# A change to a kernel

A Trainium2 kernel in raw Bass. Each change is traced through the code before it is run; then its result is given, and at the end why.

## The inputs

From the reference program:

~~~python
kernel_name = 'mk_xattn_ffn_d1_seqx_r8_78fb73'
~~~

The reference program's inputs, by name, type and shape:

~~~text
x: float32 [4, 256, 256]
itok_BxS_13_99985: int32 [4, 256]
ctx_2048: float32 [4, 256, 256]
L0_ffn_gate_w: float32 [1024, 256]
L0_ffn_gate_b: float32 [1024]
L0_ffn_val_w: float32 [1024, 256]
L0_ffn_val_b: float32 [1024]
L0_ffn_out_w: float32 [256, 1024]
L0_ffn_out_b: float32 [256]
~~~

## The kernel

This version passes the check below.

~~~python
from contextlib import ExitStack
import numpy as np
import concourse.bass as bass
from concourse import mybir
ALU = mybir.AluOpType
ACT = mybir.ActivationFunctionType
AXIS_X = mybir.AxisListType.X
F32 = mybir.dt.float32
F32R = mybir.dt.float32r
BF16 = mybir.dt.bfloat16
I32 = mybir.dt.int32
P = 128
TOKENS, D = 1024, 256
E, F = 4, 256
HIDDEN = 4 * D
VOCAB = 12500
PER_EXPERT = VOCAB // E
TILES = TOKENS // P
GROUPS = 2
GT = TILES // GROUPS
GN = GT * P
KD = D // P
KH = HIDDEN // P
FB = F // P
UNITS = GROUPS * E * FB
GU = E * FB
RING = 4
POOL_LO = (3, 4, 5, 6, 7, 9, 11, 12)
WARM_UP = 14
AHEAD = 3
BC = 2 * HIDDEN // P
QCOLS = D + P
CH = HIDDEN // 512
EPS = 1e-5
CLIP = 1e-5
QMAX = 127.0
ROUND = 12582912.0
def unit(n):
    return n // GU, n % GU // FB, n % FB
def build(nc, x, ids, ctx_t, gate_t, val_t, out_t, gate_b, val_b, out_b, eye, out):
    with ExitStack() as stack:
        def sb(name, shape, dt):
            return stack.enter_context(nc.sbuf_tensor(name, shape, dt))
        def sem(name):
            return stack.enter_context(nc.semaphore(name))
        x_sb = sb("x_sb", [P, TILES, D], F32)
        ids_sb = sb("ids_sb", [P, TOKENS], I32)
        ident = sb("ident", [P, P], F32)
        ident_bf = sb("ident_bf", [P, P], BF16)
        ones = sb("ones", [P, P], F32)
        ctx_sb = sb("ctx_sb", [P, E, KD, F], F32)
        ctx_hi = sb("ctx_hi", [P, E, KD, F], F32R)
        ctx_lo = sb("ctx_lo", [P, E, KD, F], F32R)
        ge = sb("ge", [P, E - 1, TOKENS], BF16)
        mask = sb("mask", [P, E - 1, TOKENS], BF16)
        minus_half = sb("minus_half", [P, GT], F32)
        stats = sb("stats", [P, TILES, 6], F32)
        mean_var = sb("mean_var", [P, TILES, 2], F32)
        var_eps = sb("var_eps", [P, TILES], F32)
        rstd = sb("rstd", [P, TILES], F32)
        shift = sb("shift", [P, TILES], F32)
        shift2 = sb("shift2", [P, TILES], F32)
        h = sb("h", [P, TILES, D], F32)
        ht_hi = sb("ht_hi", [P, KD, TOKENS], F32R)
        ht_lo = sb("ht_lo", [P, KD, TOKENS], F32R)
        gu = sb("gu", [P, RING, GN], F32)
        gu_hi = sb("gu_hi", [P, RING, GN], F32R)
        gu_lo = sb("gu_lo", [P, RING, GN], F32R)
        w_sb = sb("w_sb", [P, 3, 2048], F32)
        w_abs = sb("w_abs", [P, 1024], BF16)
        w_sum = sb("w_sum", [P, 3, 2], F32)
        w_all = sb("w_all", [P, 3], F32)
        gamma = sb("gamma", [P, 3], F32)
        half = sb("half", [P, 3], F32)
        round_up = sb("round_up", [P, 1], F32)
        neg_half = sb("neg_half", [P, 3], F32)
        inv_gamma = sb("inv_gamma", [P, 3], F32)
        side = sb("side", [P, 2, 2048], BF16)
        w_q = sb("w_q", [P, 3, 2048], BF16)
        bias_sb = sb("bias_sb", [P, BC], F32)
        bias_n = sb("bias_n", [P, BC], F32)
        bias_r = sb("bias_r", [P, BC], F32)
        bias_r2 = sb("bias_r2", [P, BC], F32)
        bias_part = sb("bias_part", [P, 3, BC], BF16)
        bias_rows = sb("bias_rows", [P, 2 * HIDDEN], BF16)
        out_b_sb = sb("out_b_sb", [P, D], F32)
        x1 = sb("x1", [P, TILES, D], F32)
        x1b = sb("x1b", [P, TILES, D], F32)
        stats2 = sb("stats2", [P, TILES, 6], F32)
        mean_var2 = sb("mean_var2", [P, TILES, 2], F32)
        var_eps2 = sb("var_eps2", [P, TILES], F32)
        rstd2 = sb("rstd2", [P, TILES], F32)
        h2 = h
        h2_max = sb("h2_max", [P, TILES], F32)
        step_x = sb("step_x", [P, TILES], F32)
        scale_x = sb("scale_x", [P, TILES], F32)
        scale_r = sb("scale_r", [P, TILES], F32)
        scale_r2 = sb("scale_r2", [P, TILES], F32)
        deq = sb("deq", [P, TILES, 2], F32)
        q_ext = sb("q_ext", [P, TILES, QCOLS], BF16)
        qt = sb("qt", [P, TILES, KD + 1, P], BF16)
        gate_act = sb("gate_act", [P, 2, HIDDEN], F32)
        hid = sb("hid", [P, 2, HIDDEN], F32)
        hid_max = sb("hid_max", [P, TILES], F32)
        step_h = sb("step_h", [P, TILES], F32)
        scale_h = sb("scale_h", [P, TILES], F32)
        deq_out = sb("deq_out", [P, TILES], F32)
        hid_q = sb("hid_q", [P, 2, HIDDEN], BF16)
        hid_t = sb("hid_t", [P, 2, KH, P], BF16)
        result = x_sb
        bank = [stack.enter_context(nc.psum_tensor(f"bank{i}", [P, 512], F32)) for i in range(8)]
        y_ps = [bank[j // 2][:, j % 2 * D:(j % 2 + 1) * D] for j in range(GT)]
        p_ps = [bank[2 + i][:, :] for i in range(RING)]
        gv_ps = [bank[2 + i][:, :] for i in range(4)]
        hidt_ps = [bank[i][:, :].bitcast(BF16).rearrange("p (k t) -> p k t", k=KH) for i in range(2)]
        last_hidt_ps = [bank[1 + i][:, 0:256].bitcast(BF16).rearrange("p (k t) -> p k t", k=KH // 2) for i in range(2)]
        ht_ps = [[bank[6][:, :], bank[7][:, :]], [bank[6][:, :], bank[6][:, :]]]
        qt_ps = [bank[6 + i][:, 0:QCOLS].bitcast(BF16).rearrange("p (j c) -> p j c", j=2) for i in range(2)]
        o_ps = bank[6][:, 0:D]
        total_ps = [bank[7][:, 2 * i:2 * i + 2] for i in range(3)]
        x_in = [sem(f"x_in{i}") for i in range(3)]
        ids_in = sem("ids_in")
        eye_in = sem("eye_in")
        ctx_in = [sem(f"ctx_in{e}") for e in range(E)]
        w_in = [sem(f"w_in{i}") for i in range(3)]
        bias_in = sem("bias_in")
        out_b_in = sem("out_b_in")
        consts = sem("consts")
        ident_made = sem("ident_made")
        ge_made = sem("ge_made")
        mask0_made = sem("mask0_made")
        mask_made = sem("mask_made")
        shift_made = sem("shift_made")
        shift2_made = sem("shift2_made")
        deq_out_made = sem("deq_out_made")
        ln_chain = sem("ln_chain")
        var_ready = sem("var_ready")
        rstd_made = sem("rstd_made")
        h_made = sem("h_made")
        ht_done = sem("ht_done")
        ht_hi_made = sem("ht_hi_made")
        ht_lo_made = sem("ht_lo_made")
        ctx_hi_made = sem("ctx_hi_made")
        ctx_lo_made = [sem(f"ctx_lo_made{e}") for e in range(E)]
        p_done = sem("p_done")
        silu_made = sem("silu_made")
        silu_masked_made = sem("silu_masked_made")
        gu_made = sem("gu_made")
        gu_hi_made = sem("gu_hi_made")
        gu_lo_made = {False: sem("gu_lo_made_by_vector"), True: sem("gu_lo_made_by_gpsimd")}
        y_done = sem("y_done")
        abs_summed = [sem(f"abs_summed{i}") for i in range(3)]
        w_total = sem("w_total")
        gamma_chain = sem("gamma_chain")
        gamma_made = sem("gamma_made")
        side_made = sem("side_made")
        w_q_made = sem("w_q_made")
        bias_scaled = sem("bias_scaled")
        bias_chain = sem("bias_chain")
        bias_parts = sem("bias_parts")
        bias_placed = sem("bias_placed")
        x1_made = sem("x1_made")
        x1b_made = sem("x1b_made")
        var2_ready = sem("var2_ready")
        rstd2_made = sem("rstd2_made")
        h2_made = sem("h2_made")
        scale_chain = sem("scale_chain")
        scale_x_made = sem("scale_x_made")
        coef_chain = sem("coef_chain")
        deq_made = sem("deq_made")
        coef_made = sem("coef_made")
        h2_rounded = sem("h2_rounded")
        q_made = sem("q_made")
        qt_done = sem("qt_done")
        qt_made = sem("qt_made")
        gv_done = sem("gv_done")
        gate_made = sem("gate_made")
        hid_made = sem("hid_made")
        hid_chain = sem("hid_chain")
        scale_h_made = sem("scale_h_made")
        hid_rounded = sem("hid_rounded")
        hid_q_made = sem("hid_q_made")
        hidt_done = sem("hidt_done")
        hidt_made = sem("hidt_made")
        o_done = sem("o_done")
        scaled_made = sem("scaled_made")
        result_made = sem("result_made")
        last_rounded = sem("last_rounded")
        last_q_made = sem("last_q_made")
        last_hidt_done = sem("last_hidt_done")
        last_hidt_made = [sem(f"last_hidt_made{i}") for i in range(2)]
        last_result_made = sem("last_result_made")
        stored = sem("stored")
        x_v = x.rearrange("(p j) d -> p j d", p=P)
        out_v = out.rearrange("(p j) d -> p j d", p=P)
        def wait_gu_lo(engine, n):
            by_pool = n in POOL_LO
            engine.wait_ge(gu_lo_made[by_pool], sum((m in POOL_LO) == by_pool for m in range(n + 1)))
        def make_gu_lo(engine, n):
            engine.wait_ge(gu_hi_made, n + 1)
            if n >= RING:
                engine.wait_ge(y_done, n - RING + 1)
            engine.tensor_tensor(gu_lo[:, n % RING, :], gu[:, n % RING, :], gu_hi[:, n % RING, :].bitcast(F32),
                                 ALU.subtract).then_inc(gu_lo_made[n in POOL_LO], 1)
        def in_group(g):
            return slice(g * GT, (g + 1) * GT)
        def flat(ap):
            return ap.rearrange("p a b -> p (a b)")
        block = stack.enter_context(nc.Block())
        @block.sync
        def _(sp):
            sp.dma_start(x_sb[:, 0:2, :], x_v[:, 0:2, :]).then_inc(x_in[0], 16)
            sp.dma_start(x_sb[:, 2:4, :], x_v[:, 2:4, :]).then_inc(x_in[1], 16)
            sp.dma_start(ident[:, :], eye).then_inc(eye_in, 16)
            sp.dma_start(ctx_sb[:, 0, :, :], ctx_t[:, 0, :, :]).then_inc(ctx_in[0], 16)
            sp.dma_start(ids_sb[:, :], ids.partition_broadcast(P)).then_inc(ids_in, 16)
            sp.dma_start(x_sb[:, in_group(1), :], x_v[:, in_group(1), :]).then_inc(x_in[2], 16)
            for e in range(1, E):
                sp.dma_start(ctx_sb[:, e, :, :], ctx_t[:, e, :, :]).then_inc(ctx_in[e], 16)
            for i, w in enumerate((gate_t, val_t, out_t)):
                sp.dma_start(w_sb[:, i, :], w).then_inc(w_in[i], 16)
            sp.dma_start(bias_sb[0:P // 2, :], gate_b).then_inc(bias_in, 16)
            sp.dma_start(bias_sb[P // 2:P, :], val_b).then_inc(bias_in, 16)
            sp.dma_start(out_b_sb[:, :], out_b.partition_broadcast(P)).then_inc(out_b_in, 16)
            sp.wait_ge(bias_parts, 3)
            sp.wait_ge(consts, 4)
            for row, part in enumerate((0, 1, 2, 0, 1, 0)):
                sp.dma_start(bias_rows[row:row + 1, :], bias_part[:, part, :]).then_inc(bias_placed, 16)
            for j in range(TILES):
                if j < TILES - 1:
                    sp.wait_ge(result_made, j + 1)
                else:
                    sp.wait_ge(last_result_made, 1)
                sp.dma_start(out_v[:, j, :], result[:, j, :]).then_inc(stored, 16)
            sp.wait_ge(stored, 16 * TILES)
        @block.gpsimd
        def _(pool):
            pool.memset(minus_half[:, :], -0.5).then_inc(consts, 1)
            pool.memset(ones[:, :], 1.0).then_inc(consts, 1)
            pool.memset(round_up[:, :], ROUND).then_inc(consts, 1)
            pool.memset(bias_rows[:, :], 0.0).then_inc(consts, 1)
            def make_rstd(first, count, variance, result, ready, need, made):
                pool.wait_ge(ready, need)
                tiles = slice(first, first + count)
                pool.tensor_tensor(result[:, tiles], variance[:, tiles], minus_half[:, 0:count],
                                   ALU.pow).then_inc(made, 1)
            def make_x1b(j):
                pool.wait_ge(out_b_in, 16)
                pool.wait_ge(x1_made, j // 2 + 1)
                pool.tensor_tensor(x1b[:, j, :], x1[:, j, :], out_b_sb[:, :], ALU.add).then_inc(x1b_made, 1)
            def rest_ctx(e):
                pool.wait_ge(ctx_hi_made, e + 1)
                pool.tensor_tensor(ctx_lo[:, e, :, :], ctx_sb[:, e, :, :], ctx_hi[:, e, :, :].bitcast(F32),
                                   ALU.subtract).then_inc(ctx_lo_made[e], 1)
            def add_result(j):
                pool.wait_ge(scaled_made, j + 1)
                pool.wait_ge(x1b_made, j + 1)
                pool.tensor_tensor(result[:, j, :], result[:, j, :], x1b[:, j, :], ALU.add).then_inc(result_made, 1)
            def make_q(b):
                tiles = slice(2 * b, 2 * b + 2)
                pool.wait_ge(h2_rounded, tiles.stop)
                pool.tensor_scalar(q_ext[:, tiles, 0:D], h2[:, tiles, :], -ROUND, 1.0,
                                   ALU.add, ALU.mult).then_inc(q_made, 1)
            def split_bias():
                pool.wait_ge(bias_scaled, 2)
                pool.tensor_copy(bias_part[:, 0, :], bias_n[:, :]).then_inc(bias_parts, 1)
                pool.wait_ge(bias_parts, 1)
                pool.tensor_tensor(bias_r[:, :], bias_n[:, :], bias_part[:, 0, :], ALU.subtract).then_inc(bias_chain, 1)
                pool.wait_ge(bias_chain, 1)
                pool.tensor_copy(bias_part[:, 1, :], bias_r[:, :]).then_inc(bias_parts, 1)
                pool.wait_ge(bias_parts, 2)
                pool.tensor_tensor(bias_r2[:, :], bias_r[:, :], bias_part[:, 1, :], ALU.subtract).then_inc(bias_chain, 1)
                pool.wait_ge(bias_chain, 2)
                pool.tensor_copy(bias_part[:, 2, :], bias_r2[:, :]).then_inc(bias_parts, 1)
            def coefficients(g):
                tiles = in_group(g)
                c = 4 * g
                pool.wait_ge(scale_x_made, g + 1)
                def spread(ap, n):
                    return ap[:, tiles].unsqueeze(2).to_broadcast([P, GT, n])
                def worth(i):
                    pool.tensor_scalar(deq[:, tiles, i], step_x[:, tiles], gamma[:, i:i + 1], -1.0,
                                      ALU.mult, ALU.mult).then_inc(deq_made, 1)
                pool.tensor_copy(q_ext[:, tiles, D:D + 3], spread(scale_x, 3)).then_inc(coef_chain, 1)
                worth(0)
                pool.wait_ge(coef_chain, c + 1)
                pool.tensor_tensor(scale_r[:, tiles], scale_x[:, tiles], q_ext[:, tiles, D], ALU.subtract).then_inc(coef_chain, 1)
                worth(1)
                pool.wait_ge(coef_chain, c + 2)
                pool.tensor_copy(q_ext[:, tiles, D + 3:D + 5], spread(scale_r, 2)).then_inc(coef_chain, 1)
                pool.wait_ge(coef_chain, c + 3)
                pool.tensor_tensor(scale_r2[:, tiles], scale_r[:, tiles], q_ext[:, tiles, D + 3], ALU.subtract).then_inc(coef_chain, 1)
                pool.wait_ge(coef_chain, c + 4)
                pool.tensor_copy(q_ext[:, tiles, D + 5], scale_r2[:, tiles]).then_inc(coef_made, 1)
            pool.wait_ge(consts, 1)
            make_rstd(0, 2, var_eps, rstd, var_ready, 1, rstd_made)
            make_rstd(2, 2, var_eps, rstd, var_ready, 2, rstd_made)
            pool.memset(q_ext[:, :, D:QCOLS], 0.0).then_inc(consts, 1)
            pool.wait_ge(ge_made, 1)
            pool.tensor_scalar(mask[:, 0, :], ge[:, 0, :], -1.0, 1.0, ALU.mult, ALU.add).then_inc(mask0_made, 1)
            rest_ctx(1)
            for n in range(UNITS):
                g, e, fb = unit(n)
                pool.wait_ge(silu_made, n + 1)
                if e == 0:
                    pool.wait_ge(mask0_made, 1)
                elif e < E - 1:
                    pool.wait_ge(mask_made, e)
                else:
                    pool.wait_ge(ge_made, E - 1)
                tokens = slice(g * GN, (g + 1) * GN)
                chosen = mask[:, e, tokens] if e < E - 1 else ge[:, E - 2, tokens]
                pool.tensor_tensor(gu[:, n % RING, :], gu[:, n % RING, :], chosen,
                                   ALU.mult).then_inc(silu_masked_made, 1)
                if n - 1 in POOL_LO:
                    make_gu_lo(pool, n - 1)
                if n == 0:
                    make_rstd(GT, GT, var_eps, rstd, var_ready, 3, rstd_made)
                if n == 2:
                    rest_ctx(3)
                if n == 9:
                    split_bias()
                if n == 11:
                    make_rstd(0, GT, var_eps2, rstd2, var2_ready, 1, rstd2_made)
                if n == UNITS - 1:
                    coefficients(0)
            make_q(0)
            make_q(1)
            for j in range(GT):
                make_x1b(j)
            make_rstd(GT, GT, var_eps2, rstd2, var2_ready, 2, rstd2_made)
            for j in range(TILES - 1):
                pool.wait_ge(scale_h_made, j + 1)
                pool.tensor_scalar(hid[:, j % 2, :], hid[:, j % 2, :], scale_h[:, j:j + 1], ROUND,
                                   ALU.mult, ALU.add).then_inc(hid_rounded, 1)
                pool.wait_ge(hid_rounded, j + 1)
                if j >= 2:
                    pool.wait_ge(hidt_done, j - 1)
                pool.tensor_scalar(hid_q[:, j % 2, :], hid[:, j % 2, :], -ROUND, 1.0,
                                   ALU.add, ALU.mult).then_inc(hid_q_made, 1)
                if j == 1:
                    coefficients(1)
                    make_q(2)
                    make_q(3)
                if j in (2, 3, 4):
                    make_x1b(j + 2)
                if j >= 3:
                    add_result(j - 3)
            make_x1b(TILES - 1)
            for j in range(TILES - 4, TILES - 1):
                add_result(j)
        @block.scalar
        def _(act):
            nc.scalar.preload_act_table(ACT.Silu)
            def split_ctx(e):
                act.wait_ge(ctx_in[e], 16)
                act.activation(ctx_hi[:, e, :, :], ctx_sb[:, e, :, :], ACT.Copy).then_inc(ctx_hi_made, 1)
            def split_ht(g, k):
                act.wait_ge(ht_done, KD * g + k + 1)
                act.activation(ht_hi[:, k, g * GN:(g + 1) * GN], ht_ps[g][k], ACT.Copy).then_inc(ht_hi_made, 1)
            def sum_weights(c):
                act.wait_ge(w_in[1], 16)
                if c:
                    act.wait_ge(abs_summed[1], 1)
                act.activation(w_abs[:, :], w_sb[:, 1, c * 1024:(c + 1) * 1024], ACT.Abs,
                               accum_out=w_sum[:, 1, c:c + 1]).then_inc(abs_summed[1], 1)
            def find_side(i, c):
                act.wait_ge(gamma_made, 3 * (i + 1))
                if i == 2:
                    act.wait_ge(w_q_made, 2 * (c + 1))
                part = slice(c * 1024, (c + 1) * 1024)
                act.activation(side[:, i % 2, part], w_sb[:, i, part], ACT.Sign, scale=-1.0,
                               bias=half[:, i:i + 1]).then_inc(side_made, 1)
            def round_h2(j):
                act.wait_ge(scale_x_made, j // GT + 1)
                act.wait_ge(h2_made, j + 1)
                act.wait_ge(consts, 3)
                act.activation(h2[:, j, :], h2[:, j, :], ACT.Identity, scale=scale_x[:, j:j + 1],
                               bias=round_up[:, :]).then_inc(h2_rounded, 1)
            def norm(j, source, rs, sh, target, made):
                act.activation(target[:, j, :], source[:, j, :], ACT.Identity, scale=rs[:, j:j + 1],
                               bias=sh[:, j:j + 1]).then_inc(made, 1)
            def copy_qt(g, b):
                act.wait_ge(qt_done, 2 * g + b + 1)
                j = g * GT + 2 * b
                act.activation(qt[:, j:j + 2, :, :].rearrange("p j k t -> p (j k t)"),
                               flat(qt_ps[max(b, g)]), ACT.Copy).then_inc(qt_made, 1)
            split_ctx(0)
            split_ht(0, 0)
            split_ht(0, 1)
            for e in range(1, E):
                split_ctx(e)
            for n in range(UNITS + 1):
                if n < UNITS:
                    act.wait_ge(p_done, n + 1)
                    if n >= RING:
                        wait_gu_lo(act, n - RING)
                    act.activation(gu[:, n % RING, :], p_ps[n % RING], ACT.Silu).then_inc(silu_made, 1)
                if n >= 1:
                    m = n - 1
                    act.wait_ge(gu_made, m + 1)
                    if m >= RING:
                        act.wait_ge(y_done, m - RING + 1)
                    act.activation(gu_hi[:, m % RING, :], gu[:, m % RING, :], ACT.Copy).then_inc(gu_hi_made, 1)
                if n == 1:
                    act.wait_ge(shift_made, 1)
                if n in (1, 2):
                    norm(2 * n + 2, x_sb, rstd, shift, h, h_made)
                    norm(2 * n + 3, x_sb, rstd, shift, h, h_made)
                if n in (3, 4):
                    sum_weights(n - 3)
                if n in (4, 6):
                    split_ht(1, n // 2 - 2)
                if n in (5, 6):
                    find_side(0, n - 5)
                if n in (7, 8):
                    find_side(1, n - 7)
                if n in (10, 11):
                    find_side(2, n - 10)
                if n == 12:
                    act.wait_ge(shift2_made, 1)
                if n in (12, 13):
                    norm(2 * n - 24, x1, rstd2, shift2, h2, h2_made)
                    norm(2 * n - 23, x1, rstd2, shift2, h2, h2_made)
                if n == UNITS - 1:
                    round_h2(0)
                    round_h2(1)
            round_h2(2)
            round_h2(3)
            copy_qt(0, 0)
            copy_qt(0, 1)
            def scale_output(j):
                act.wait_ge(o_done, j + 1)
                act.wait_ge(deq_out_made, j + 1)
                act.activation(result[:, j, :], o_ps, ACT.Copy,
                               scale=deq_out[:, j:j + 1]).then_inc(scaled_made, 1)
            for j in range(TILES + 1):
                if j >= 3:
                    scale_output(j - 3)
                for c in range(CH):
                    if j < TILES:
                        act.wait_ge(gv_done, CH * j + c + 1)
                        act.wait_ge(deq_made, 2 * (j // GT) + 1)
                        if j >= 2:
                            act.wait_ge(hid_made, CH * (j - 2) + c + 1)
                        act.activation(gate_act[:, j % 2, c * 512:(c + 1) * 512], gv_ps[2 * c], ACT.Silu,
                                       scale=deq[:, j, 0:1]).then_inc(gate_made, 1)
                    if c == 0 and j >= 2:
                        m = j - 2
                        act.wait_ge(hidt_done, m + 1)
                        if m >= 2:
                            act.wait_ge(o_done, m - 1)
                        act.activation(hid_t[:, m % 2, :, :], hidt_ps[m % 2], ACT.Copy).then_inc(hidt_made, 1)
                        if j in (3, 4):
                            copy_qt(1, j - 3)
                if j == 1:
                    act.wait_ge(shift2_made, 2)
                    for t in range(GT, TILES):
                        norm(t, x1, rstd2, shift2, h2, h2_made)
                if j == 2:
                    for t in range(GT, TILES):
                        round_h2(t)
            act.wait_ge(last_hidt_done, 1)
            act.wait_ge(o_done, TILES - 2)
            act.activation(hid_t[:, 1, 0:KH // 2, :], last_hidt_ps[0], ACT.Copy).then_inc(last_hidt_made[0], 1)
            scale_output(TILES - 2)
        @block.vector
        def _(dve):
            count = {"ln": 0}
            def stats_of(tiles, source, st, ready=None):
                for j in tiles:
                    if ready is not None:
                        dve.wait_ge(ready, j // 2 + 1)
                    dve.bn_stats(st[:, j, :], source[:, j, :]).then_inc(ln_chain, 1)
                    count["ln"] += 1
            def variance_of(tiles, st, mv, ve, ready):
                before = count["ln"]
                for i, j in enumerate(tiles):
                    dve.wait_ge(ln_chain, before - len(tiles) + i + 1)
                    dve.bn_aggr(mv[:, j, :], st[:, j, :]).then_inc(ln_chain, 1)
                count["ln"] += len(tiles)
                dve.wait_ge(ln_chain, count["ln"])
                tiles = slice(tiles[0], tiles[-1] + 1)
                dve.tensor_scalar(ve[:, tiles], mv[:, tiles, 1], EPS, None, ALU.add).then_inc(ready, 1)
            def shift_of(g, mv, rs, sh, ready, need, made):
                dve.wait_ge(ready, need)
                tiles = in_group(g)
                dve.scalar_tensor_tensor(sh[:, tiles], mv[:, tiles, 0], -1.0, rs[:, tiles],
                                         ALU.mult, ALU.mult).then_inc(made, 1)
            def rest_ht(g, k):
                tokens = slice(g * GN, (g + 1) * GN)
                dve.wait_ge(ht_hi_made, KD * g + k + 1)
                dve.tensor_tensor(ht_lo[:, k, tokens], ht_ps[g][k], ht_hi[:, k, tokens].bitcast(F32),
                                  ALU.subtract).then_inc(ht_lo_made, 1)
            def rest_ctx(e):
                dve.wait_ge(ctx_hi_made, e + 1)
                dve.tensor_tensor(flat(ctx_lo[:, e, :, :]), flat(ctx_sb[:, e, :, :]),
                                  flat(ctx_hi[:, e, :, :]).bitcast(F32), ALU.subtract).then_inc(ctx_lo_made[e], 1)
            def make_ge(i):
                dve.wait_ge(ids_in, 16)
                dve.tensor_scalar(ge[:, i, :], ids_sb[:, :], float((i + 1) * PER_EXPERT), None,
                                  ALU.is_ge).then_inc(ge_made, 1)
            def make_mask(e):
                dve.wait_ge(ge_made, e + 1)
                dve.tensor_tensor(mask[:, e, :], ge[:, e - 1, :], ge[:, e, :], ALU.subtract).then_inc(mask_made, 1)
            def make_gamma(i):
                dve.wait_ge(w_total, i + 1)
                dve.tensor_reduce(w_all[:, i:i + 1], total_ps[i], AXIS_X, ALU.add).then_inc(gamma_chain, 1)
                dve.wait_ge(gamma_chain, 2 * i + 1)
                dve.tensor_scalar(gamma[:, i:i + 1], w_all[:, i:i + 1], 1.0 / (HIDDEN * D), CLIP, ALU.mult,
                                  ALU.max).then_inc(gamma_chain, 1)
                dve.tensor_scalar(half[:, i:i + 1], w_all[:, i:i + 1], 0.5 / (HIDDEN * D), 0.5 * CLIP, ALU.mult,
                                  ALU.max).then_inc(gamma_made, 1)
                dve.tensor_scalar(neg_half[:, i:i + 1], w_all[:, i:i + 1], -0.5 / (HIDDEN * D), -0.5 * CLIP,
                                  ALU.mult, ALU.min).then_inc(gamma_made, 1)
                dve.wait_ge(gamma_chain, 2 * i + 2)
                dve.reciprocal(inv_gamma[:, i:i + 1], gamma[:, i:i + 1]).then_inc(gamma_made, 1)
            def sum_weights(i, c):
                dve.wait_ge(w_in[i], 16)
                dve.tensor_reduce(w_sum[:, i, c:c + 1], w_sb[:, i, c * 1024:(c + 1) * 1024], AXIS_X, ALU.add,
                                  apply_absolute_value=True).then_inc(abs_summed[i], 1)
            def quantise(i, c):
                part = slice(c * 512, (c + 1) * 512)
                dve.wait_ge(side_made, 2 * i + c // 2 + 1)
                dve.scalar_tensor_tensor(w_q[:, i, part], w_sb[:, i, part], neg_half[:, i:i + 1],
                                         side[:, i % 2, part], ALU.is_lt, ALU.min).then_inc(w_q_made, 1)
            def scale_bias():
                dve.wait_ge(bias_in, 32)
                dve.wait_ge(gamma_made, 6)
                for i in range(2):
                    rows = slice(i * P // 2, (i + 1) * P // 2)
                    dve.tensor_scalar(bias_n[rows, :], bias_sb[rows, :], inv_gamma[rows, i:i + 1], -1.0,
                                      ALU.mult, ALU.mult).then_inc(bias_scaled, 1)
            def add_y(g):
                dve.wait_ge(y_done, GU * (g + 1))
                for b in range(2):
                    tiles = slice(g * GT + 2 * b, g * GT + 2 * b + 2)
                    dve.tensor_tensor(flat(x1[:, tiles, :]), flat(x_sb[:, tiles, :]), bank[b][:, :],
                                      ALU.add).then_inc(x1_made, 1)
            def find_max(g, half_of):
                tiles = slice(g * GT + 2 * half_of, g * GT + 2 * half_of + 2)
                dve.wait_ge(h2_made, tiles.stop)
                dve.tensor_reduce(h2_max[:, tiles], h2[:, tiles, :], AXIS_X, ALU.max,
                                  apply_absolute_value=True).then_inc(scale_chain, 1)
            def scales_x(g):
                tiles = in_group(g)
                c = 3 * g + 2
                dve.wait_ge(scale_chain, c)
                dve.tensor_scalar(step_x[:, tiles], h2_max[:, tiles], CLIP, 1.0 / QMAX, ALU.max,
                                  ALU.mult).then_inc(scale_chain, 1)
                dve.wait_ge(scale_chain, c + 1)
                dve.reciprocal(scale_x[:, tiles], step_x[:, tiles]).then_inc(scale_x_made, 1)
            def gu_unit(n):
                dve.wait_ge(silu_masked_made, n + 1)
                dve.tensor_tensor(gu[:, n % RING, :], gu[:, n % RING, :], p_ps[n % RING], ALU.mult).then_inc(gu_made, 1)
            first, second = [0, 1], [2, 3]
            for i, tiles in enumerate((first, second)):
                dve.wait_ge(x_in[i], 16)
                stats_of(tiles, x_sb, stats)
                variance_of(tiles, stats, mean_var, var_eps, var_ready)
            for i, tiles in enumerate((first, second)):
                dve.wait_ge(rstd_made, i + 1)
                for j in tiles:
                    dve.tensor_scalar(h[:, j, :], x_sb[:, j, :], mean_var[:, j, 0:1], rstd[:, j:j + 1],
                                      ALU.subtract, ALU.mult).then_inc(h_made, 1)
            rest_ctx(0)
            make_ge(0)
            rest_ht(0, 0)
            rest_ht(0, 1)
            dve.wait_ge(x_in[2], 16)
            stats_of([4, 5, 6, 7], x_sb, stats)
            variance_of([4, 5, 6, 7], stats, mean_var, var_eps, var_ready)
            rest_ctx(2)
            make_ge(1)
            def beside(n):
                if n == 0:
                    make_mask(1)
                    shift_of(1, mean_var, rstd, shift, rstd_made, 3, shift_made)
                if n == 1:
                    make_ge(2)
                if n == 2:
                    make_mask(2)
                    dve.wait_ge(eye_in, 16)
                    dve.tensor_copy(ident_bf[:, :], ident[:, :]).then_inc(ident_made, 1)
                if n in (2, 3):
                    sum_weights(0, n - 2)
                if n in (4, 6):
                    rest_ht(1, n // 2 - 2)
                    make_gamma(n // 2 - 2)
                if n in (5, 7):
                    sum_weights(2, n // 2 - 2)
                if n == 6:
                    quantise(0, 0)
                    quantise(0, 1)
                if n == 7:
                    quantise(0, 2)
                if n == 8:
                    scale_bias()
                    quantise(0, 3)
                    quantise(1, 0)
                if n == 9:
                    quantise(1, 1)
                    add_y(0)
                    make_gamma(2)
                if n == 10:
                    stats_of([0, 1, 2, 3], x1, stats2, x1_made)
                    variance_of([0, 1, 2, 3], stats2, mean_var2, var_eps2, var2_ready)
                    quantise(1, 2)
                if n == 11:
                    quantise(1, 3)
                    shift_of(0, mean_var2, rstd2, shift2, rstd2_made, 1, shift2_made)
                if n in (12, 13):
                    find_max(0, n - 12)
                if n == 12:
                    quantise(2, 0)
                if n == 13:
                    scales_x(0)
                if n == 15:
                    quantise(2, 1)
            for n in range(UNITS + 1):
                lo_first = n in (1, 2, UNITS - 2, UNITS - 1, UNITS)
                if lo_first:
                    make_gu_lo(dve, n - 1)
                if n < UNITS:
                    gu_unit(n)
                if n > 0 and not lo_first and n - 1 not in POOL_LO:
                    make_gu_lo(dve, n - 1)
                beside(n)
            for c in range(2, 4):
                quantise(2, c)
            add_y(1)
            stats_of([4, 5], x1, stats2, x1_made)
            def make_hid(j, c):
                dve.wait_ge(gate_made, CH * j + c + 1)
                if j >= 2:
                    dve.wait_ge(hid_q_made, j - 1)
                part = slice(c * 512, (c + 1) * 512)
                dve.scalar_tensor_tensor(hid[:, j % 2, part], gv_ps[2 * c + 1], deq[:, j, 1:2],
                                         gate_act[:, j % 2, part], ALU.mult, ALU.mult).then_inc(hid_made, 1)
            def finish(j):
                dve.wait_ge(o_done, j + 1)
                dve.wait_ge(x1b_made, j + 1)
                dve.scalar_tensor_tensor(result[:, j, :], o_ps, deq_out[:, j:j + 1], x1b[:, j, :],
                                         ALU.mult, ALU.add).then_inc(last_result_made, 1)
            for j in range(TILES):
                make_hid(j, 0)
                if j == 0:
                    stats_of([6, 7], x1, stats2, x1_made)
                make_hid(j, 1)
                dve.wait_ge(hid_made, CH * (j + 1))
                dve.tensor_reduce(hid_max[:, j:j + 1], hid[:, j % 2, :], AXIS_X, ALU.max,
                                  apply_absolute_value=True).then_inc(hid_chain, 1)
                if j == 0:
                    variance_of([4, 5, 6, 7], stats2, mean_var2, var_eps2, var2_ready)
                if j == 1:
                    find_max(1, 0)
                dve.wait_ge(hid_chain, 2 * j + 1)
                dve.tensor_scalar(step_h[:, j:j + 1], hid_max[:, j:j + 1], CLIP, 1.0 / QMAX, ALU.max,
                                  ALU.mult).then_inc(hid_chain, 1)
                dve.wait_ge(hid_chain, 2 * j + 2)
                dve.reciprocal(scale_h[:, j:j + 1], step_h[:, j:j + 1]).then_inc(scale_h_made, 1)
                dve.tensor_scalar(deq_out[:, j:j + 1], step_h[:, j:j + 1], gamma[:, 2:3], -1.0, ALU.mult,
                                  ALU.mult).then_inc(deq_out_made, 1)
                if j == 0:
                    shift_of(1, mean_var2, rstd2, shift2, rstd2_made, 2, shift2_made)
                if j == 1:
                    find_max(1, 1)
                    scales_x(1)
            j = TILES - 1
            dve.wait_ge(scale_h_made, TILES)
            for c in range(2):
                part = slice(c * 512, (c + 1) * 512)
                dve.tensor_scalar(hid[:, j % 2, part], hid[:, j % 2, part], scale_h[:, j:j + 1], ROUND,
                                  ALU.mult, ALU.add).then_inc(last_rounded, 1)
            dve.wait_ge(hidt_done, j - 1)
            for c in range(2):
                part = slice(c * 512, (c + 1) * 512)
                dve.wait_ge(last_rounded, c + 1)
                dve.tensor_scalar(hid_q[:, j % 2, part], hid[:, j % 2, part], -ROUND, 1.0,
                                  ALU.add, ALU.mult).then_inc(last_q_made, 1)
            dve.wait_ge(last_hidt_done, 2)
            dve.tensor_copy(hid_t[:, 1, KH // 2:KH, :], last_hidt_ps[1]).then_inc(last_hidt_made[1], 1)
            dve.wait_ge(deq_out_made, TILES)
            finish(TILES - 1)
        @block.tensor
        def _(pe):
            def transpose_h(g, k):
                pe.wait_ge(eye_in, 16)
                if g:
                    pe.wait_ge(ht_lo_made, KD + k)
                for j in range(GT):
                    pe.wait_ge(h_made, g * GT + j + 1)
                    last = pe.transpose(ht_ps[g][k][:, j * P:(j + 1) * P],
                                        h[:, g * GT + j, k * P:(k + 1) * P], ident[:, :])
                last.then_inc(ht_done, 1)
            def product(n):
                g, e, fb = unit(n)
                tokens = slice(g * GN, (g + 1) * GN)
                if n >= RING:
                    pe.wait_ge(gu_made, n - RING + 1)
                pe.wait_ge(ctx_hi_made, e + 1)
                terms = ((ctx_hi, ht_hi), (ctx_lo, ht_hi), (ctx_hi, ht_lo))
                for i, (w, moving) in enumerate(terms):
                    for k in range(KD):
                        if i == 0:
                            pe.wait_ge(ht_hi_made, KD * g + k + 1)
                        if i == 1:
                            pe.wait_ge(ctx_lo_made[e], 1)
                        if i == 2:
                            pe.wait_ge(ht_lo_made, KD * g + k + 1)
                        last = pe.matmul(p_ps[n % RING], w[:, e, k, fb * P:(fb + 1) * P], moving[:, k, tokens],
                                         start=(i + k == 0), stop=(i == 2 and k == KD - 1))
                last.then_inc(p_done, 1)
            def project(n):
                g, e, fb = unit(n)
                first, final = n % GU == 0, n % GU == GU - 1
                wait_gu_lo(pe, n)
                for j in range(GT):
                    if first and g:
                        pe.wait_ge(x1_made, j // 2 + 1)
                    tokens = slice(j * P, (j + 1) * P)
                    pe.matmul(y_ps[j], gu_hi[:, n % RING, tokens], ctx_hi[:, e, fb, :],
                              start=first and j % 2 == 0, stop=False, skip_group_check=True)
                    pe.matmul(y_ps[j], gu_hi[:, n % RING, tokens], ctx_lo[:, e, fb, :],
                              start=False, stop=False, skip_group_check=True)
                    last = pe.matmul(y_ps[j], gu_lo[:, n % RING, tokens], ctx_hi[:, e, fb, :],
                                     start=False, stop=final and j % 2 == 1, skip_group_check=True)
                last.then_inc(y_done, 1)
            def total_weights(i):
                pe.wait_ge(abs_summed[i], 2)
                pe.wait_ge(ht_lo_made, KD)
                if i:
                    pe.wait_ge(gamma_chain, 2 * i - 1)
                pe.wait_ge(consts, 2)
                pe.matmul(total_ps[i], ones[:, :], w_sum[:, i, :], start=True, stop=True).then_inc(w_total, 1)
            def transpose_q(g, b):
                pe.wait_ge(q_made, 2 * g + b + 1)
                pe.wait_ge(coef_made, g + 1)
                pe.wait_ge(ident_made, 1)
                pe.wait_ge(gamma_chain, 5)
                pe.wait_ge(ht_lo_made, KD * GROUPS)
                if g:
                    pe.wait_ge(qt_made, 2 + b)
                for j in range(2):
                    for k in range(KD + 1):
                        last = pe.transpose(qt_ps[max(b, g)][:, j, k * P:(k + 1) * P],
                                            q_ext[:, g * GT + 2 * b + j, k * P:(k + 1) * P], ident_bf[:, :])
                last.then_inc(qt_done, 1)
            gate_val = [w_q[:, i, :].rearrange("p (k n) -> p k n", k=KD) for i in range(2)]
            w_out = w_q[:, 2, :].rearrange("p (k n) -> p k n", k=KH)
            def gate_value(j, c):
                if j == 0:
                    pe.wait_ge(gu_made, UNITS - 2 + 2 * c)
                    pe.wait_ge(w_q_made, 8)
                    pe.wait_ge(bias_placed, 16 * 6)
                else:
                    pe.wait_ge(hid_made, CH * (j - 1) + c + 1)
                pe.wait_ge(qt_made, j // 2 + 1)
                for i in range(2):
                    for k in range(KD):
                        pe.matmul(gv_ps[2 * c + i], qt[:, j, k, :], gate_val[i][:, k, c * 512:(c + 1) * 512],
                                  start=(k == 0), stop=False)
                    last = pe.matmul(gv_ps[2 * c + i], qt[:, j, KD, :],
                                     bias_rows[:, i * HIDDEN + c * 512:i * HIDDEN + (c + 1) * 512],
                                     start=False, stop=True)
                last.then_inc(gv_done, 1)
            def transpose_hidden(j):
                if j < 2:
                    pe.wait_ge(x1_made, TILES // 2)
                else:
                    pe.wait_ge(hidt_made, j - 1)
                pe.wait_ge(hid_q_made, j + 1)
                for k in range(KH):
                    last = pe.transpose(hidt_ps[j % 2][:, k, :], hid_q[:, j % 2, k * P:(k + 1) * P], ident_bf[:, :])
                last.then_inc(hidt_done, 1)
            def output(j):
                if j == 0:
                    pe.wait_ge(w_q_made, 12)
                    pe.wait_ge(qt_made, 1)
                else:
                    pe.wait_ge(scaled_made, j)
                pe.wait_ge(hidt_made, j + 1)
                for k in range(KH):
                    last = pe.matmul(o_ps, hid_t[:, j % 2, k, :], w_out[:, k, :],
                                     start=(k == 0), stop=(k == KH - 1))
                last.then_inc(o_done, 1)
            pe.wait_ge(consts, 2)
            for _ in range(WARM_UP):
                pe.matmul(p_ps[0][:, 0:P], ones[:, :], ones[:, :], start=True, stop=True)
            transpose_h(0, 0)
            transpose_h(0, 1)
            for n in range(AHEAD):
                product(n)
            for n in range(UNITS):
                if n < GU:
                    product(n + AHEAD)
                elif n + AHEAD + 1 < UNITS:
                    if n == GU:
                        product(n + AHEAD)
                    product(n + AHEAD + 1)
                project(n)
                if n in (1, 3):
                    transpose_h(1, n // 2)
                if n in (2, 4):
                    total_weights(n // 2 - 1)
                if n == 6:
                    total_weights(2)
                if n == UNITS - 2:
                    transpose_q(0, 0)
            transpose_q(0, 1)
            gate_value(0, 0)
            gate_value(0, 1)
            gate_value(1, 0)
            gate_value(1, 1)
            for j in range(TILES - 1):
                if j + 2 < TILES:
                    gate_value(j + 2, 0)
                transpose_hidden(j)
                if j in (1, 2):
                    transpose_q(1, j - 1)
                if j + 2 < TILES:
                    gate_value(j + 2, 1)
                output(j)
            for c in range(2):
                pe.wait_ge(last_q_made, c + 1)
                pe.wait_ge(hidt_made, TILES - 2)
                pe.wait_ge(hid_made, CH * TILES)
                for k in range(c * KH // 2, (c + 1) * KH // 2):
                    last = pe.transpose(last_hidt_ps[c][:, k % (KH // 2), :], hid_q[:, 1, k * P:(k + 1) * P], ident_bf[:, :])
                last.then_inc(last_hidt_done, 1)
            pe.wait_ge(scaled_made, TILES - 1)
            for k in range(KH):
                if k % (KH // 2) == 0:
                    pe.wait_ge(last_hidt_made[k // (KH // 2)], 1)
                last = pe.matmul(o_ps, hid_t[:, 1, k, :], w_out[:, k, :], start=(k == 0), stop=(k == KH - 1))
            last.then_inc(o_done, 1)
def kernel(x, itok_BxS_13_99985, ctx_2048, L0_ffn_gate_w, L0_ffn_gate_b, L0_ffn_val_w, L0_ffn_val_b,
           L0_ffn_out_w, L0_ffn_out_b):
    import concourse.bacc as bacc
    from concourse.bass_utils import run_bass_kernel_spmd
    def lay(a):
        return np.ascontiguousarray(a)
    x, ids = np.asarray(x), np.asarray(itok_BxS_13_99985)
    ctx, gate, val, wo = (np.asarray(a) for a in (ctx_2048, L0_ffn_gate_w, L0_ffn_val_w, L0_ffn_out_w))
    arrays = {
        "x": lay(x.reshape(TOKENS, D)),
        "ids": lay(ids.reshape(P, TILES).T).reshape(TOKENS),
        "ctx_t": lay(ctx.transpose(0, 2, 1).reshape(E, KD, P, F).transpose(2, 0, 1, 3)),
        "gate_t": lay(gate.T.reshape(KD, P, HIDDEN).transpose(1, 0, 2)).reshape(P, KD * HIDDEN),
        "val_t": lay(val.T.reshape(KD, P, HIDDEN).transpose(1, 0, 2)).reshape(P, KD * HIDDEN),
        "out_t": lay(wo.T.reshape(KH, P, D).transpose(1, 0, 2)).reshape(P, KH * D),
        "gate_b": lay(np.asarray(L0_ffn_gate_b).reshape(P // 2, BC)),
        "val_b": lay(np.asarray(L0_ffn_val_b).reshape(P // 2, BC)),
        "out_b": lay(np.asarray(L0_ffn_out_b)),
        "eye": np.eye(P, dtype=np.float32),
    }
    nc = bacc.Bacc("TRN2", target_bir_lowering=False, num_devices=1)
    args = [nc.dram_tensor(name, a.shape, mybir.dt.from_np(a.dtype), kind="ExternalInput").ap()
            for name, a in arrays.items()]
    out = nc.dram_tensor("out", (TOKENS, D), F32, kind="ExternalOutput").ap()
    build(nc, *args, out)
    r = run_bass_kernel_spmd(nc, [arrays], core_ids=[0])
    return r.results[0]["out"].reshape(x.shape)
~~~

## The check

Each version is built for the chip and then run in the instruction-level simulator with its race detector on. The run must end, and the outputs must be finite and agree with the reference within bounds. A version can fail by a data race, a semaphore race, a deadlock, NaN or inf, wrong values, a read of memory that it has not written, or a refusal by the build. The simulator fills memory that was never written with NaN and refuses most reads of bytes that still belong to an earlier tile.

## Change 1, to the kernel above

~~~diff
--- before.py
+++ after.py
@@ -102,6 +102,7 @@
         gate_act = sb("gate_act", [P, 2, HIDDEN], F32)
         hid = sb("hid", [P, 2, HIDDEN], F32)
         hid_max = sb("hid_max", [P, TILES], F32)
+        last_max = sb("last_max", [P, 2], F32)
         step_h = sb("step_h", [P, TILES], F32)
         scale_h = sb("scale_h", [P, TILES], F32)
         deq_out = sb("deq_out", [P, TILES], F32)
@@ -185,8 +186,9 @@
         o_done = sem("o_done")
         scaled_made = sem("scaled_made")
         result_made = sem("result_made")
-        last_rounded = sem("last_rounded")
-        last_q_made = sem("last_q_made")
+        last_max_chain = sem("last_max_chain")
+        last_rounded = [sem(f"last_rounded{i}") for i in range(2)]
+        last_q_made = [sem(f"last_q_made{i}") for i in range(2)]
         last_hidt_done = sem("last_hidt_done")
         last_hidt_made = [sem(f"last_hidt_made{i}") for i in range(2)]
         last_result_made = sem("last_result_made")
@@ -342,13 +344,20 @@
                     coefficients(1)
                     make_q(2)
                     make_q(3)
-                if j in (2, 3, 4):
+                if j in (2, 3, 4, 5):
                     make_x1b(j + 2)
                 if j >= 3:
                     add_result(j - 3)
-            make_x1b(TILES - 1)
-            for j in range(TILES - 4, TILES - 1):
-                add_result(j)
+            add_result(TILES - 4)
+            pool.wait_ge(scale_h_made, TILES)
+            pool.tensor_scalar(hid[:, 1, 512:HIDDEN], hid[:, 1, 512:HIDDEN], scale_h[:, TILES - 1:TILES], ROUND,
+                               ALU.mult, ALU.add).then_inc(last_rounded[1], 1)
+            pool.wait_ge(last_rounded[1], 1)
+            pool.wait_ge(hidt_done, TILES - 2)
+            pool.tensor_scalar(hid_q[:, 1, 512:HIDDEN], hid[:, 1, 512:HIDDEN], -ROUND, 1.0,
+                               ALU.add, ALU.mult).then_inc(last_q_made[1], 1)
+            add_result(TILES - 3)
+            add_result(TILES - 2)
         @block.scalar
         def _(act):
             nc.scalar.preload_act_table(ACT.Silu)
@@ -642,46 +651,59 @@
                 dve.wait_ge(x1b_made, j + 1)
                 dve.scalar_tensor_tensor(result[:, j, :], o_ps, deq_out[:, j:j + 1], x1b[:, j, :],
                                          ALU.mult, ALU.add).then_inc(last_result_made, 1)
-            for j in range(TILES):
+            def largest(j, part, result, made):
+                dve.tensor_reduce(result[:, j:j + 1], hid[:, j % 2, part], AXIS_X, ALU.max,
+                                  apply_absolute_value=True).then_inc(made, 1)
+            def scales_h(j):
+                dve.wait_ge(hid_chain, 2 * j + 2)
+                dve.reciprocal(scale_h[:, j:j + 1], step_h[:, j:j + 1]).then_inc(scale_h_made, 1)
+                dve.tensor_scalar(deq_out[:, j:j + 1], step_h[:, j:j + 1], gamma[:, 2:3], -1.0, ALU.mult,
+                                  ALU.mult).then_inc(deq_out_made, 1)
+            last = TILES - 1
+            for j in range(last):
                 make_hid(j, 0)
                 if j == 0:
                     stats_of([6, 7], x1, stats2, x1_made)
                 make_hid(j, 1)
-                dve.wait_ge(hid_made, CH * (j + 1))
-                dve.tensor_reduce(hid_max[:, j:j + 1], hid[:, j % 2, :], AXIS_X, ALU.max,
-                                  apply_absolute_value=True).then_inc(hid_chain, 1)
                 if j == 0:
                     variance_of([4, 5, 6, 7], stats2, mean_var2, var_eps2, var2_ready)
+                dve.wait_ge(hid_made, CH * (j + 1))
+                largest(j, slice(0, HIDDEN), hid_max, hid_chain)
                 if j == 1:
                     find_max(1, 0)
                 dve.wait_ge(hid_chain, 2 * j + 1)
                 dve.tensor_scalar(step_h[:, j:j + 1], hid_max[:, j:j + 1], CLIP, 1.0 / QMAX, ALU.max,
                                   ALU.mult).then_inc(hid_chain, 1)
-                dve.wait_ge(hid_chain, 2 * j + 2)
-                dve.reciprocal(scale_h[:, j:j + 1], step_h[:, j:j + 1]).then_inc(scale_h_made, 1)
-                dve.tensor_scalar(deq_out[:, j:j + 1], step_h[:, j:j + 1], gamma[:, 2:3], -1.0, ALU.mult,
-                                  ALU.mult).then_inc(deq_out_made, 1)
+                scales_h(j)
                 if j == 0:
                     shift_of(1, mean_var2, rstd2, shift2, rstd2_made, 2, shift2_made)
                 if j == 1:
                     find_max(1, 1)
                     scales_x(1)
-            j = TILES - 1
+            make_hid(last, 0)
+            dve.wait_ge(hid_made, CH * last + 1)
+            largest(0, slice(0, 512), last_max, last_max_chain)
+            dve.wait_ge(last_max_chain, 1)
+            dve.tensor_scalar(last_max[:, 1:2], last_max[:, 0:1], CLIP, None, ALU.max).then_inc(last_max_chain, 1)
+            make_hid(last, 1)
+            dve.wait_ge(hid_made, CH * TILES)
+            largest(last, slice(512, HIDDEN), hid_max, hid_chain)
+            dve.wait_ge(hid_chain, 2 * last + 1)
+            dve.wait_ge(last_max_chain, 2)
+            dve.tensor_scalar(step_h[:, last:TILES], hid_max[:, last:TILES], last_max[:, 1:2], 1.0 / QMAX, ALU.max,
+                              ALU.mult).then_inc(hid_chain, 1)
+            scales_h(last)
             dve.wait_ge(scale_h_made, TILES)
-            for c in range(2):
-                part = slice(c * 512, (c + 1) * 512)
-                dve.tensor_scalar(hid[:, j % 2, part], hid[:, j % 2, part], scale_h[:, j:j + 1], ROUND,
-                                  ALU.mult, ALU.add).then_inc(last_rounded, 1)
-            dve.wait_ge(hidt_done, j - 1)
-            for c in range(2):
-                part = slice(c * 512, (c + 1) * 512)
-                dve.wait_ge(last_rounded, c + 1)
-                dve.tensor_scalar(hid_q[:, j % 2, part], hid[:, j % 2, part], -ROUND, 1.0,
-                                  ALU.add, ALU.mult).then_inc(last_q_made, 1)
+            dve.tensor_scalar(hid[:, 1, 0:512], hid[:, 1, 0:512], scale_h[:, last:TILES], ROUND,
+                              ALU.mult, ALU.add).then_inc(last_rounded[0], 1)
+            dve.wait_ge(last_rounded[0], 1)
+            dve.wait_ge(hidt_done, last - 1)
+            dve.tensor_scalar(hid_q[:, 1, 0:512], hid[:, 1, 0:512], -ROUND, 1.0,
+                              ALU.add, ALU.mult).then_inc(last_q_made[0], 1)
             dve.wait_ge(last_hidt_done, 2)
             dve.tensor_copy(hid_t[:, 1, KH // 2:KH, :], last_hidt_ps[1]).then_inc(last_hidt_made[1], 1)
             dve.wait_ge(deq_out_made, TILES)
-            finish(TILES - 1)
+            finish(last)
         @block.tensor
         def _(pe):
             def transpose_h(g, k):
@@ -822,7 +844,7 @@
                     gate_value(j + 2, 1)
                 output(j)
             for c in range(2):
-                pe.wait_ge(last_q_made, c + 1)
+                pe.wait_ge(last_q_made[c], 1)
                 pe.wait_ge(hidt_made, TILES - 2)
                 pe.wait_ge(hid_made, CH * TILES)
                 for k in range(c * KH // 2, (c + 1) * KH // 2):
~~~

### Trace

1. The diff, hunk by hunk.
   - Hunk 1 adds `last_max` [P, 2] F32 in SBUF.
   - Hunk 2 adds semaphore `last_max_chain` and splits `last_rounded` and `last_q_made` into two semaphores each.
   - Hunk 3 (Pool) moves `make_x1b(7)` into the loop at j = 5, then rounds and quantises columns 512:1024 of `hid[:, 1]` between `add_result(4)` and `add_result(5)`.
   - Hunk 4 (Vector) adds helpers `largest` and `scales_h`, cuts the loop to tiles 0..6, and writes tile 7 out by hand: a maximum over the first half into `last_max`, a maximum over the second half into `hid_max`, and the rounding of columns 0:512 only.
   - Hunk 5 (TensorE) waits on `last_q_made[c]` for 1.

2. Space. `last_max` adds 8 bytes per partition and three more semaphores appear. Growth is small, so no sum is needed.

3. Does the moved `make_x1b` keep the count meaning? `x1b_made` is raised for tiles 0..3 ahead of the loop, then for j = 2, 3, 4, 5 it handles tiles 4, 5, 6, 7. The eighth increment is tile 7, and `finish(last)` waits `x1b_made` for 8. `add_result(j)` waits j + 1, which stays in tile order. This agrees.

4. Does Pool stall on `add_result(4)` before the rounding of tile 7? It waits `scaled_made` 5. `scale_output(4)` runs on ScalarE at its j = 7 step and waits `o_done` 5, from `output(4)`. That needs `hidt_made` 5, whose producer follows `hidt_done` 5 and therefore `hid_q_made` 5. None of these needs Pool's new block. `add_result(5)` and `add_result(6)` come after the new block: `output(6)` waits `scaled_made` 6, raised by ScalarE, not Pool. No cycle arises.

5. Pool's new block. `pool.wait_ge(scale_h_made, TILES)` waits for 8, the reciprocal of tile 7, which follows both halves of `make_hid(7, ·)` and both reductions through `hid_chain`. It writes `hid[:, 1, 512:HIDDEN]`; Vector writes `hid[:, 1, 0:512]`. The columns are disjoint. The second operation waits `last_rounded[1]` for 1. The overwrite of `hid_q[:, 1]` waits `hidt_done` 6, which means tile 5's transpose, the previous user of slot 1, is complete. Both operands are in SBUF, legal for GpSimd.

6. TensorE. For c = 0, k = 0..3 reads columns 0:512 after `last_q_made[0]`; for c = 1, k = 4..7 reads 512:1024 after `last_q_made[1]`. Each semaphore has one producer increment, so the split removes any ambiguity between engines.

7. Counters on Vector. After tiles 0..6 `hid_chain` stands at 14. `largest(last, ..., hid_chain)` makes 15 and the wait is `2 * last + 1` = 15. The `step_h` instruction makes 16, and `scales_h(7)` waits 16. `last_max_chain` goes 1 then 2, with waits 1 and 2. The pointer scalar `last_max[:, 1:2]` is written by the clamp before the wait for 2. These counts hold.

8. What does each call of `largest` read? The body is `dve.tensor_reduce(result[:, j:j + 1], hid[:, j % 2, part], ...)`. One argument j chooses both the result column and the slot of `hid`.
   - Tiles 0..6: j = 3 gives slot 1, column 3 of `hid_max`; j = 6 gives slot 0. Correct.
   - `largest(last, slice(512, HIDDEN), hid_max, hid_chain)`: 7 % 2 = 1, slot 1, correct.
   - `largest(0, slice(0, 512), last_max, last_max_chain)`: 0 % 2 = 0, so it reads `hid[:, 0, 0:512]`. Tile 7's first half was written by `make_hid(7, 0)` to `hid[:, 7 % 2, 0:512]`, slot 1.
   
   The wait `hid_made` 15 just above is raised by the write to slot 1, not by a write to the slot that is read; of slot 0 it covers Vector's own earlier writes, not Pool's.

9. Who else touches `hid[:, 0]` at that time? Tile 6 is in slot 0. Pool at j = 6 waits `scale_h_made` 7, then writes `hid[:, 0, :]` in place with `ALU.mult, ALU.add` and ROUND. That increment comes from Vector's `scales_h(6)`, which precedes the read in question. So Pool's write is released before Vector reaches `largest(0, ...)`. Is the read held until the write is over? Between them Vector waits:
   - `gate_made` 15 in `make_hid(7, 0)`;
   - `hid_q_made` 6 there, the quantising of tile 5, which Pool performs before its j = 6 rounding;
   - `hid_made` 15, Vector's own.
   
   Could `gate_made` 15 carry Pool's tile 6 work? ScalarE's gate for j = 7, c = 0 waits `gv_done` 15, `deq_made` 3 and `hid_made` 11. `gate_value(7, 0)` on TensorE stands in its j = 5 pass, before `transpose_hidden(5)`, and waits `hid_made` 13. ScalarE's earlier steps reach `scale_output(4)` at most. None of this follows `hid_rounded` 7 or `hid_q_made` 7.

10. Is the write held until the read is over instead? Pool at j = 6 waits only `scale_h_made` 7 and its own earlier work, none of which follows `last_max_chain`. So the Vector read of `hid[:, 0, 0:512]` and the Pool write of `hid[:, 0, :]` are unordered both ways. The Trainium skill's architecture page states that engines run in parallel and synchronise only through semaphores, so an unsynchronised pair of this kind is a real hazard.

11. The values are at fault too. The reduction yields tile 6's maximum or, after the rounding, about 12582912, which would make tile 7's step huge. Tile 7's own first half is never measured. That would give finite wrong values, but only at the final comparison.

12. Weighing. The space, Pool block, TensorE waits and counters close. The slot of `largest(0, ...)` does not: it produces a cross-engine read and write with no ordering path, which the race detector meets during the run, before any comparison of outputs. The forecast is a data race on `hid` slot 0, with wrong values behind it.

Verdict before the run: it fails with a data race (chance of passing: 3 in 100).

### Result

The version failed with a data race.

~~~text
RaceCondition: Single-core race (core 0)
READ(hid) without proper synchronization with prior op WRITE(hid) which is Pool instruction #89, but this READ is only synchronized with Pool instructions through #86.
Prior Instruction I-291 :  PL TensorScalarPtr wait:S[scale_h_made]>=7 out=[dt.float32@hid_set:[[2048, 128], [1, 1024]]] in=[dt.float32@hid_set:[[2048, 128], [1, 1024]], dt.float32@scale_h_set+6:[[8, 128], [1, 1]], 12582912] op0=AluOpType.mult reverse0=False op1=AluOpType.add reverse1=False apply_transpose=False is_tensor_scalar_addr=False is_scalar_tensor_tensor=False is_tensor_tensor_scan=False negate_second_output=False  update:S[hid_rounded]++1
Current Instruction I-929 : DVE TensorReduce wait:S[hid_made]>=15 out=[dt.float32@last_max_set:[[2, 128], [1, 1]]] in=[dt.float32@hid_set:[[2048, 128], [1, 512]]] op=AluOpType.max axis=AxisListType.X apply_absolute_value=True  update:S[last_max_chain]++1
~~~

## Trying a fix

Steps 8 to 10 found this fault: `largest(0, ...)` is the reading I-929, released by `hid_made` 15 and covered only through Pool #86. I-291, Pool #89, writes tile 6 after `scale_h_made` 7. The repair must read slot 1 while keeping result column 0 of `last_max`.

~~~diff
--- before.py
+++ after.py
@@ -683,5 +683,6 @@
             make_hid(last, 0)
             dve.wait_ge(hid_made, CH * last + 1)
-            largest(0, slice(0, 512), last_max, last_max_chain)
+            dve.tensor_reduce(last_max[:, 0:1], hid[:, last % 2, 0:512], AXIS_X, ALU.max,
+                              apply_absolute_value=True).then_inc(last_max_chain, 1)
             dve.wait_ge(last_max_chain, 1)
             dve.tensor_scalar(last_max[:, 1:2], last_max[:, 0:1], CLIP, None, ALU.max).then_inc(last_max_chain, 1)
~~~

The reduction now reads the bytes that `make_hid(last, 0)` wrote, and `hid_made` 15 covers that write. Pool's next write to slot 1 waits for `scale_h_made` 8, which follows both reductions. `last_max_chain` still reaches 2, `hid_chain` 16, and no space is added. The remaining risk is a second fault in the new Pool block or the two-scalar maximum, but their waits and slots agree in a recount. Chance of passing: 93 in 100.

The patched version passed the check.

The pass bears out the forecast: the first-half maximum of tile 7 now reads slot 1, behind `hid_made` 15, and no second fault appeared; the patched version was not run on a chip. The patch cures the fault, adds no wait, and keeps the split of the last tile and the Pool block. One call no longer goes through `largest`. The other two calls pass the true tile index, so no other place needs mending.

## Why change 1 failed

The rule is from the Trainium skill's architecture page: engines run in parallel and only semaphores order them. Before the change, the reduction used the true tile index for both the column and the slot, and the rounding of that slot, by Pool for tiles 0..6 and by Vector for tile 7, waited for the scale made from it.

A chip would be harmed (not run): by the code, tile 7's first half never enters its maximum, whichever engine wins.

The trace in hindsight. The forecast was right. Step 8 decided it by working out 0 % 2 = 0; steps 9 and 10 showed the read and Pool's write unordered both ways.

One slip, in step 11: "yields tile 6's maximum" should be the maximum of tile 6's columns 0:512 only, since the slice is `slice(0, 512)`. The wrong values are real by the code but were not seen, because the race stopped the run first; the patched version reads slot 1 and does not have them.

The pass of the patched version settles the doubts about Pool's new block, the counters and the TensorE waits, in the simulator.

To carry over. When code becomes a helper, check whether one index argument selects both the output column and a ring slot, and evaluate the slot at each call, with a literal index or not.
